# A change to a kernel

A Trainium2 kernel in raw Bass. Each change is traced through the code before it is run; then its result is given, and at the end why.

## The inputs

From the reference program:

~~~python
kernel_name = 'mk_flamingo_gated_d4_seqx_r8_60f9cd'
~~~

The reference program's inputs, by name, type and shape:

~~~text
x: float32 [16, 128, 256]
ctx_1024: float32 [16, 128, 128]
fside_BxSx2_0: float32 [16, 128, 2]
mask_BxS2_bf1: bool [16, 128]
g_xattn: float32 [4]
g_ffn: float32 [4]
L0_xattn_Wq: float32 [256, 256]
L0_xattn_Wkv: float32 [128, 512]
L0_xattn_Wout: float32 [256, 256]
L0_xattn_bout: float32 [256]
L0_ffn_w1: float32 [704, 256]
L0_ffn_w2: float32 [256, 704]
L0_ffn_w3: float32 [704, 256]
L1_xattn_Wq: float32 [256, 2048]
L1_xattn_Wk: float32 [128, 1024]
L1_xattn_Wv: float32 [128, 1024]
L1_xattn_Wo: float32 [2048, 256]
L1_ffn_ln1_w: float32 [256]
L1_ffn_ln2_w: float32 [256]
L1_ffn_Wq: float32 [256, 256]
L1_ffn_Wk: float32 [256, 256]
L1_ffn_Wv: float32 [256, 256]
L1_ffn_Wo: float32 [256, 256]
L1_ffn_A: float32 [256, 16]
L1_ffn_B: float32 [16, 1024]
L1_ffn_W_in_base: float32 [1024, 256]
L1_ffn_W_up_base: float32 [1024, 256]
L1_ffn_W_down: float32 [256, 1024]
L2_xattn_Wq: float32 [256, 2048]
L2_xattn_Wk: float32 [128, 2048]
L2_xattn_Wv: float32 [128, 2048]
L2_xattn_Wo: float32 [2048, 256]
L2_xattn_gq: float32 [128]
L2_xattn_gk: float32 [128]
L2_ffn_w_gate: float32 [1024, 256]
L2_ffn_w_up: float32 [1024, 256]
L2_ffn_w_down: float32 [256, 1024]
L3_xattn_Wq: float32 [256, 256]
L3_xattn_bq: float32 [256]
L3_xattn_Wk: float32 [128, 256]
L3_xattn_bk: float32 [256]
L3_xattn_Wv: float32 [128, 256]
L3_xattn_bv: float32 [256]
L3_xattn_Wkv_dca: float32 [128, 512]
L3_xattn_bkv_dca: float32 [512]
L3_xattn_qn_w: float32 [16]
L3_xattn_qn_b: float32 [16]
L3_xattn_kn_w: float32 [16]
L3_xattn_kn_b: float32 [16]
L3_xattn_kn_dca_w: float32 [16]
L3_xattn_kn_dca_b: float32 [16]
L3_xattn_Wo: float32 [256, 256]
L3_xattn_bo: float32 [256]
L3_ffn_router_w: float32 [256, 8]
L3_ffn_w1: float32 [8, 256, 1024]
L3_ffn_w2: float32 [8, 512, 256]
L3_ffn_w_gate: float32 [256, 1024]
L3_ffn_w_up: float32 [256, 1024]
L3_ffn_w_down: float32 [1024, 256]
~~~

## The kernel

This version passes the check below. Parts that the changes do not touch are left out, as marked.

~~~python
from contextlib import ExitStack
import numpy as np
import concourse.bass as bass
from concourse import mybir
ALU = mybir.AluOpType
ACT = mybir.ActivationFunctionType
F32 = mybir.dt.float32
BF16 = mybir.dt.bfloat16
F32R = mybir.dt.float32r
U8 = mybir.dt.uint8
I32 = mybir.dt.int32
AX = mybir.AxisListType.X
BATCH, TOK, DIM, CDIM = 16, 128, 256, 128
P = 128
KD = DIM // P
GROUP = 4
TURNS = BATCH // GROUP
GT = GROUP * TOK
HID0 = 704
HID0P = 768
# ... lines 21 to 24 left out
MAGIC = 12582912.0
# ... lines 26 to 28 left out
UH = 512
# ... lines 30 to 32 left out
TOPK = 2
SLOTS = (BATCH * TOK * TOPK - EXPERTS) // P + EXPERTS
LAYOUT = [
# ... lines 36 to 46 left out
WIDTH = [sum(c for _, c in part) for part in LAYOUT]
class Count:
    def __init__(self, sem):
        self.sem, self.base, self.per, self.turns = sem, 1, 0, 0
    def begin(self, per, turns=TURNS):
        self.base += self.per * self.turns
        self.per, self.turns = per, turns
    def at(self, i, n):
        return i * self.per + (self.base + n)
def build(nc, x_in, ctxT_in, ctx_in, pos_in, mrow_in, mcol_in, gates_in, weights, wo_in, modb_in, experts_in, rows_in, rows_out, out):
    with ExitStack() as ctx:
        def sb(name, shape, dt=F32):
            return ctx.enter_context(nc.sbuf_tensor(name, shape, dt))
        def count(name):
            return Count(ctx.enter_context(nc.semaphore(name)))
        X = sb("X", [P, BATCH, DIM])
        XNT = sb("XNT", [P, KD, BATCH * TOK])
        ROUTED = len(LAYOUT) - 1
        TG = sb("TG", [P, 8])
# ... lines 66 to 69 left out
        CAUSAL = sb("CAUSAL", [P, 2, P], BF16)
        ONES = sb("ONES", [P, P])
        ONESB = sb("ONESB", [1, P], BF16)
        MHALF = sb("MHALF", [P, 64])
        AQ = sb("AQ", [P, BATCH])
        RW = sb("RW", [P, BATCH, 2 + EXPERTS])
# ... lines 76 to 81 stand in the diff
        arenas = ExitStack()
        WREG = [arenas.enter_context(nc.sbuf_tensor(f"WREG{r}", [P, max(WIDTH[r:ROUTED:2])], F32)) for r in range(2)]
        PS = [ctx.enter_context(nc.psum_tensor(f"PS{b}", [P, 512], F32)) for b in range(8)]
        PSB = [b[:, :].bitcast(BF16) for b in PS]
        w_loaded = [count(f"w_loaded{s}") for s in range(len(LAYOUT))]
        inputs_loaded = count("inputs_loaded")
        ln_var, ln_power = count("ln_var"), count("ln_power")
        stored = count("stored")
        dve_step, act_step, pool_step = count("dve_step"), count("act_step"), count("pool_step")
        rstd_in, rstd_out = count("rstd_in"), count("rstd_out")
        xn_ready, xnT_ps, xnT_sb = count("xn_ready"), count("xnT_ps"), count("xnT_sb")
        copied = count("copied")
        ctx_loaded = count("ctx_loaded")
        qk_ps, v_ps, qk_pad, qkT_ps, qkT_sb, v_sb = (count(n) for n in ("qk_ps", "v_ps", "qk_pad", "qkT_ps", "qkT_sb", "v_sb"))
        s_ps, s_sub, p_exp, p_norm, pT_ps, pT_sb, av_ps = (count(n) for n in ("s_ps", "s_sub", "p_exp", "p_norm", "pT_ps", "pT_sb", "av_ps"))
        o_tok, oT_ps, oT_sb, out_ps, x_done = (count(n) for n in ("o_tok", "oT_ps", "oT_sb", "out_ps", "x_done"))
        gu_ps, silu_done, h_done, down_ps = (count(n) for n in ("gu_ps", "silu_done", "h_done", "down_ps"))
        sq_done = count("sq_done")
        p_sum = count("p_sum")
        av_sb, avT_ps, qk_read = count("av_sb"), count("avT_ps"), count("qk_read")
        gained, zeroed = count("gained"), count("zeroed")
# ... lines 103 to 108 stand in the diff
        raw_loaded = [count("raw_loaded0"), count("raw_loaded1")]
        q_ps, qT_sb, q_scaled, qT_ps = count("q_ps"), count("qT_sb"), count("q_scaled"), count("qT_ps")
        k_ps, k_sq, k_var, k_rstd, k_scaled, kT_ps, kT_sb = (count(n) for n in ("k_ps", "k_sq", "k_var", "k_rstd", "k_scaled", "kT_ps", "kT_sb"))
        ctx_hi, ctx_lo, wk_hi, wk_lo, wq_hi, wq_lo = (count(n) for n in ("ctx_hi", "ctx_lo", "wk_hi", "wk_lo", "wq_hi", "wq_lo"))
        def plain(name):
            return ctx.enter_context(nc.semaphore(name))
# ... lines 115 to 125 left out
        STEPS = 256
        scope = [None, 0]
        def tile(name, shape, dt=F32):
            return scope[0].enter_context(nc.sbuf_tensor(f"{name}_{scope[1]}", shape, dt))
        class Chain:
            def __init__(self, eng, cnt, i=0):
                self.eng, self.cnt, self.i, self.n = eng, cnt, i, 0
            def step(self, ins):
                self.n += 1
                ins.then_inc(self.cnt.sem, 1)
            def settle(self):
                self.eng.wait_ge(self.cnt.sem, self.cnt.at(self.i, self.n))
            def link(self, ins):
                self.step(ins)
                self.settle()
            def close(self):
                self.settle()
                self.eng.sem_inc(self.cnt.sem, STEPS - self.n)
        def w(s, name):
            at = 0
            for n, c in LAYOUT[s]:
                if n == name:
                    return WREG[s % 2][:, at:at + c]
                at += c
            raise KeyError(name)
        def wk(s, name, k):
            return w(s, name).rearrange("p (k n) -> p k n", k=k)
        def load_weights(sp, s):
            half = WIDTH[s] // 2
            for a, b in ((0, half), (half, WIDTH[s])):
                sp.dma_start(WREG[s % 2][:, a:b], weights[s][:, a:b]).then_inc(w_loaded[s].sem, 16)
        def begin(turns, **per):
            for name, n in per.items():
                named[name].begin(n, turns)
        def ln_stats(dve, ch, b, n, mine=()):
# ... lines 161 to 173 left out
            ch.settle()
            dve.tensor_scalar(LNV[:, bass.ds(b, n)], LNA[:, 0:n, 1], 1e-5, None, ALU.add).then_inc(ln_var.sem, 1)
            ch.step(dve.tensor_copy(LNM[:, bass.ds(b, n)], LNA[:, 0:n, 0]))
# ... lines 177 to 183 stand in the diff
                     out_ps=out_ps, x_done=x_done, gu_ps=gu_ps, silu_done=silu_done, h_done=h_done,
                     down_ps=down_ps, sq_done=sq_done, gained=gained, zeroed=zeroed, p_sum=p_sum, av_sb=av_sb, avT_ps=avT_ps, qk_read=qk_read, s_max=s_max, m_pad=m_pad, mT_ps=mT_ps, mT_sb=mT_sb,
# ... lines 186 to 189 left out
        def first_block():
# ... lines 191 to 194 left out
            turn = angles[:, 128:256].rearrange("p (c b f) -> p c b f", c=2, b=BATCH)
            pos = tile("pos", [P, BATCH, 2])[:, :, :]
            mcol8 = tile("mcol8", [P, BATCH], U8)[:, :]
            with nc.Block() as block:
                @block.sync
                def _(sp):
                    sp.dma_start(pos, pos_in).then_inc(inputs_loaded.sem, 16)
                    sp.dma_start(mcol8, mcol_in).then_inc(inputs_loaded.sem, 16)
                    sp.dma_start(gates[:, :], gates_in).then_inc(inputs_loaded.sem, 16)
                    for g in range(TURNS):
                        part = slice(g * GROUP, (g + 1) * GROUP)
                        sp.dma_start(X[:, part, :], x_in[:, part, :]).then_inc(x_loaded[g], 16)
                    load_weights(sp, 0)
                @block.gpsimd
                def _(pool):
# ... lines 210 to 215 left out
                    ch.step(pool.memset(ONES[:, :], 1.0))
                    ch.step(pool.memset(ONESB[:, :], 1.0))
# ... lines 218 to 223 stand in the diff
                    for m in (IDENT, IDENTB):
                        ch.step(pool.affine_select(out=m[:, :], in_=m[:, :], compare_op=ALU.not_equal, fill=1.0,
                                                   base=0, pattern=[[-1, P]], channel_multiplier=1))
                    for a, sign in enumerate((1, -1)):
# ... lines 228 to 233 left out
                def _(dve):
                    ch = Chain(dve, dve_step)
                    dve.wait_ge(inputs_loaded.sem, 16 * INPUTS)
                    for f, freq in enumerate((1.0, 10000.0 ** -0.5)):
                        for c in range(2):
                            dst = ang[:, c, :, :].rearrange("p b (a f) -> p b a f", f=2)[:, :, :, f]
# ... lines 240 to 248 left out
                    dve.sem_inc(s_sub.sem, 1)
# ... lines 250 to 252 left out
                    dve.wait_ge(p_exp.sem, p_exp.at(0, 1))
                    ch.close()
                @block.scalar
                def _(act):
                    act.wait_ge(s_sub.sem, s_sub.at(0, 1))
                    nc.scalar.activation(SINCOS[:, :, :, :], ang, ACT.Sin).then_inc(act_step.sem, 1)
# ... lines 259 to 265 stand in the diff
            XN = tile("xn", [P, BATCH, DIM]) if rows is None else rows
# ... lines 267 to 272 stand in the diff
                    def _(sp):
                        load_weights(sp, prefetch)
                if loads is not None:
                    block.sync(loads)
                @block.vector
                def _(dve):
# ... lines 279 to 281 left out
                    for b in range(BATCH):
                        if stats and b % GROUP == 0:
# ... lines 284 to 287 left out
                            dve.wait_ge(ln_power.sem, ln_power.at(0, b // GROUP + 1))
                        ins = dve.tensor_scalar(XN[:, b, :], X[:, b, :], LNM[:, b:b + 1], LNR[:, b:b + 1], ALU.subtract, ALU.mult)
                        if kind == "plain" and b % GROUP == GROUP - 1:
                            ins.then_inc(xn_ready.sem, 1)
                        elif kind != "plain":
                            ch.step(ins)
                    if rms:
                        ch.settle()
                        for b in range(BATCH):
                            if b >= 2:
                                dve.wait_ge(dve_step.sem, dve_step.at(0, BATCH + 2 * (b - 1)))
# ... lines 299 to 302 left out
                        ch.settle()
                        dve.tensor_scalar(var[:, :], aux[:, :], 1.0 / DIM, 1e-6, ALU.mult, ALU.add).then_inc(rstd_in.sem, 1)
                        dve.wait_ge(rstd_out.sem, rstd_out.at(0, 1))
                        for g in range(TURNS):
                            part = XN[:, g * GROUP:(g + 1) * GROUP, :]
# ... lines 308 to 313 stand in the diff
                        ch.step(dve.tensor_scalar(AQ[:, :], aux[:, :], 1.0 / 127.0, None, ALU.mult))
                        ch.link(dve.reciprocal(rinv[:, :], aux[:, :]))
                        ch.link(dve.tensor_scalar(rinv[:, :], rinv[:, :], 127.0, None, ALU.mult))
                        for b in range(BATCH):
                            ch.step(dve.tensor_scalar(XN[:, b, :], XN[:, b, :], rinv[:, b:b + 1], MAGIC, ALU.mult, ALU.add))
# ... lines 319 to 332 stand in the diff
                        pool.wait_ge(rstd_in.sem, rstd_in.at(0, 1))
# ... lines 334 to 339 stand in the diff
                            if g >= 2:
                                pe.wait_ge(xnT_sb.sem, xnT_sb.at(g - 2, k + 1))
                            for b in range(GROUP):
                                ins = pe.transpose(PS[2 * (g % 2) + k][:, b * P:(b + 1) * P],
                                                   XN[:, g * GROUP + b, k * P:(k + 1) * P], IDENT[:, :])
# ... lines 345 to 355 stand in the diff
            PER = P // SL
            NS = NH // 4
            MR = 3 * HD
            NM = 4 if seg else 2
            V = 64 if seg else 32
# ... lines 361 to 386 left out
            with nc.Block() as block:
# ... lines 388 to 417 left out
                if seg:
                    ORDER = ("score_t", "turn_max", "score", "turn_av", "attended", "rstd", "copy_x", "av", "add", "pad_max", "turn", "heads",
                             "turn_out", "out", "project", "pads", "squares", "value")
                elif causal:
                    ORDER = ("score_t", "turn_max", "score", "turn_av", "attended", "copy_x", "av", "add", "pad_max", "turn", "heads",
# ... lines 423 to 429 stand in the diff
                    if seg:
                        return part.rearrange("p h (a v) -> p h a v", a=2)[:, :, :, 0:HD]
# ... lines 432 to 457 left out
                def _(sp):
                    if not causal:
                        sp.wait_ge(pool_step.sem, pool_step.at(0, VINIT))
# ... lines 461 to 712 left out
                def _(dve):
# ... lines 714 to 853 left out
                    def attended(b, n, r):
# ... lines 855 to 858 left out
                        if seg:
                            O = AVT[:, :].rearrange("p (t a v) -> p t a v", a=2, v=V // 2)
# ... lines 861 to 871 left out
                        O = AVT[:, :].rearrange("p (a v) -> p a v", v=V)
# ... lines 873 to 1236 left out
        def normed_attention(s, tg):
            W, STEP = 2, 8
            turns = BATCH // W
            WT = W * TOK
# ... lines 1241 to 1305 left out
                def _(sp):
                    for i in range(turns):
                        if i >= 2:
                            sp.wait_ge(ctx_lo.sem, ctx_lo.at(i - 2, 1))
                            sp.wait_ge(copied.sem, copied.at(i - 2, 1))
                        if i:
                            sp.wait_ge(ctx_loaded.sem, ctx_loaded.at(i - 1, 16))
                            sp.wait_ge(raw_loaded[0].sem, raw_loaded[0].at(i - 1, 16))
                        sp.dma_start(CT[:, i % 2, :, :], ctxT_in[:, i * W:(i + 1) * W, :]).then_inc(ctx_loaded.sem, 16)
                        sp.dma_start(CR[:, i % 2, :, :], ctx_in[:, i * W:(i + 1) * W, :]).then_inc(raw_loaded[0].sem, 16)
                        if i == 1:
                            sp.wait_ge(v_ps.sem, v_ps.at(0, UNITS))
                            load_weights(sp, 5)
# ... lines 1319 to 1552 left out
        def ffn_block(s, kind, pairs, tg=None, MODT=None):
# ... lines 1554 to 1562 left out
            H = tile("H", [P, 2, GT])
            HHI, HLO = tile("HHI", [P, 2, GT], F32R), tile("HLO", [P, 2, GT], F32R)
            scale = tile("scale", [P, 2, BATCH]) if moe else None
# ... lines 1566 to 1597 left out
            with nc.Block() as block:
                if mod:
                    @block.sync
                    def _(sp):
                        sp.dma_start(modb[:, :], modb_in).then_inc(modb_loaded.sem, 16)
                if moe:
                    @block.sync
                    def _(sp):
                        with sp.Fori(1, pairs) as q:
                            for a in range(2):
                                sp.wait_ge(w_lo.sem, w_lo.at(0, 4 * q + (2 * a - 2)))
                                sp.dma_start(raw[a], experts_in[:, bass.ds(2 * q + (a - 2), 1), :].rearrange("p a n -> p (a n)"))\
                                    .then_inc(raw_loaded[a].sem, 16)
# ... lines 1611 to 1713 left out
                def _(dve):
# ... lines 1715 to 1729 left out
                    def hidden(ch, q, n):
                        dve.wait_ge(silu_done.sem, silu_done.at(q, n + 1))
                        h = H[:, n % 2, :]
                        ch.link(dve.tensor_tensor(h, h, PS[2 + n % 2][:, :], ALU.mult))
                        if n >= 2:
                            dve.wait_ge(down_ps.sem, down_ps.at(q, n - 1))
                        ch.link(dve.tensor_copy(HHI[:, n % 2, :], h))
                        dve.tensor_tensor(HLO[:, n % 2, :], h, HHI[:, n % 2, :].bitcast(F32), ALU.subtract).then_inc(h_done.sem, 1)
                    def combine(ch, q, t):
                        a, g = divmod(t, TURNS)
                        dve.wait_ge(down_ps.sem, down_ps.at(q, NF * (t + 1)))
                        dve.wait_ge(x_done.sem, x_done.at(q, t))
                        for b in range(GROUP):
                            xb = X[:, g * GROUP + b, :]
# ... lines 1744 to 1750 left out
                        ins.then_inc(x_done.sem, 1)
                    def stats(ch, q, t):
                        ln_stats(dve, ch, (t - TURNS) * GROUP, GROUP, [(x_done, x_done.at(q, t + 1))])
                    def pair(q):
                        ch = Chain(dve, dve_step, q)
                        if moe:
                            dve.wait_ge(x_done.sem, x_done.at(q, 0))
# ... lines 1758 to 1760 left out
                        for n in range(T * NF):
# ... lines 1762 to 1764 left out
                            if n % NF == NF - 1 and n // NF > TURNS:
                                stats(ch, q, n // NF - 1)
                        combine(ch, q, T - 1)
# ... lines 1768 to 1887 stand in the diff
                            if c == 0:
# ... lines 1889 to 1923 stand in the diff
            at_unit = [KD * EXPERTS + SLOTS, KD * EXPERTS + SLOTS + UNIT]
            NF = UH // P
            STEPS_U = TURNS * NF
            GU = KD * UH
            XN_SLOT, RAW_SLOT = EXPERTS - 3, EXPERTS - 1
# ... lines 1929 to 1948 left out
            def unit_gate_up(pe, X2, n):
                XHI, XLO = X2
                t, f = divmod(n, NF)
                if n >= 2:
                    pe.wait_ge(h_done.sem, h_done.at(0, n - 1))
# ... lines 1954 to 1960 left out
            def unit_down(pe, H2, n):
# ... lines 1962 to 1966 left out
                for b in range(GROUP):
                    bank = PS[4 + 2 * (t % 2) + b // 2]
                    tok = slice(b * TOK, (b + 1) * TOK)
# ... lines 1970 to 2018 left out
            def unit_tiles():
                X2 = tile("XHI", [P, 2, KD, GT], F32R), tile("XLO", [P, 2, KD, GT], F32R)
                H = tile("H", [P, 2, GT])
                H2 = tile("HHI", [P, 2, GT], F32R), tile("HLO", [P, 2, GT], F32R)
                return X2, H, H2
            def front_block():
# ... lines 2025 to 2042 left out
                raw = expert(RAW_SLOT)
                HALF = UNIT // 2
                with nc.Block() as block:
                    @block.sync
                    def _(sp):
                        sp.wait_ge(unit_lo, 2)
                        load_expert(sp, RAW_SLOT)
                        sp.wait_ge(scattered, 16 * TOPK * BATCH)
                        for e in range(XN_SLOT, RAW_SLOT):
                            load_expert(sp, e)
# ... lines 2053 to 2070 left out
                    @block.scalar
                    def _(act):
                        act.wait_ge(unit_loaded[0], 16)
                        act.copy(WHI[:, 0:HALF], raw[:, 0:HALF]).then_inc(unit_hi, 1)
                        unit_x_high(act, X2, 0)
                        act.copy(WHI[:, HALF:UNIT], raw[:, HALF:UNIT]).then_inc(unit_hi, 1)
                        act.wait_ge(quant_step.sem, 5)
                        act.activation(ex, ex, ACT.Exp).then_inc(p_exp.sem, 1)
                        unit_x_high(act, X2, 1)
                        for n in range(STEPS_U):
                            unit_silu(act, H, n)
                            if n % NF == 1 and 0 < n // NF < TURNS - 1:
                                unit_x_high(act, X2, n // NF + 1)
                    @block.gpsimd
                    def _(pool):
                        def low(j):
                            pool.wait_ge(unit_hi, j + 1)
                            cols = slice(j * HALF, (j + 1) * HALF)
                            pool.tensor_tensor(WLO[:, cols], raw[:, cols], WHI[:, cols].bitcast(F32), ALU.subtract).then_inc(unit_lo, 1)
# ... lines 2090 to 2155 left out
            def slots_block():
# ... lines 2157 to 2159 left out
                H, HT = tile("H", [P, 3, UH]), tile("HT", [P, 3, UH])
# ... lines 2161 to 2207 left out
                        def gate_up(i, c, off):
                            n = i * 6 + c
                            pe.wait_ge(slot_xT, n + 1)
                            if after(n, 2):
                                pe.wait_ge(slot_h, n - 1)
                            for which, (bank, done) in enumerate(((gate(c), slot_gate), (up(c), slot_up))):
                                for k in range(KD):
                                    ins = pe.matmul(bank[:, :], XT[:, c % 3, k, :], EXP[:, bass.ds(off + (which * GU + k * UH), UH)],
                                                    start=(k == 0), stop=(k == KD - 1))
                                ins.then_inc(done, 1)
                        def turn_hidden(i, c):
                            n = i * 6 + c
                            pe.wait_ge(slot_h, n + 1)
                            if after(n, 1):
                                pe.wait_ge(slot_hT, n)
                            for f in range(NF):
                                ins = pe.transpose(hidden_t[:, f * P:(f + 1) * P], H[:, c % 3, f * P:(f + 1) * P], IDENT[:, :])
                            ins.then_inc(slot_hT_ps, 1)
# ... lines 2226 to 2268 left out
                    def _(pool):
                        for j in range(2):
                            pool.wait_ge(unit_hi, j + 3)
                            cols = slice(j * HALF, (j + 1) * HALF)
                            pool.tensor_tensor(WLO[:, cols], RAW[:, cols], WHI[:, cols].bitcast(F32), ALU.subtract).then_inc(unit_lo, 1)
# ... lines 2274 to 2281 left out
                        def hidden(i, c):
                            n = i * 6 + c
                            dve.wait_ge(slot_silu, n + 1)
                            dve.wait_ge(slot_up, n + 1)
                            dve.tensor_tensor(H[:, c % 3, :], H[:, c % 3, :], up(c)[:, :], ALU.mult).then_inc(slot_h, 1)
# ... lines 2287 to 2302 left out
            def back_block():
# ... lines 2304 to 2306 left out
                with nc.Block() as block:
                    @block.sync
                    def _(sp):
                        for g in range(TURNS):
                            sp.wait_ge(group_done, g + 1)
                            part = slice(g * GROUP, (g + 1) * GROUP)
                            sp.dma_start(out[:, part, :], X[:, part, :]).then_inc(stored.sem, 16)
                        sp.wait_ge(stored.sem, 16 * TURNS)
                    @block.tensor
                    def _(pe):
                        pe.wait_ge(unit_lo, 4)
                        unit_steps(pe, X2, H2)
                    @block.scalar
                    def _(act):
                        for t in range(2):
                            unit_x_high(act, X2, t)
                        for n in range(STEPS_U):
                            unit_silu(act, H, n)
                            if n % NF == 1 and 0 < n // NF < TURNS - 1:
                                unit_x_high(act, X2, n // NF + 1)
# ... lines 2327 to 2341 left out
                    def _(dve):
                        ch = Chain(dve, dve_step)
                        def add_routed(j):
                            b, k = divmod(j, TOPK)
                            xb = X[:, b, :]
# ... lines 2347 to 2349 left out
                        for n in range(STEPS_U):
# ... lines 2351 to 2353 left out
                            if n >= 4:
                                lo, hi = (n - 4) * TOPK * BATCH // 12, (n - 3) * TOPK * BATCH // 12
                                ch.settle()
                                dve.wait_ge(x_done.sem, x_done.at(0, (n - 2) // NF))
# ... lines 2358 to 2365 left out
                        dve.wait_ge(x_done.sem, x_done.at(0, TURNS))
# ... lines 2367 to 2378 left out
        keep = []
        def modulation(first):
# ... lines 2381 to 2387 stand in the diff
            return load
# ... lines 2389 to 2396 stand in the diff
            lambda: small_attention(3, None, 16, 16, "causal", MODT=modulation(True)),
            lambda: ffn_block(3, "mod", 1, 5, MODT=modulation(False)),
            lambda: norm_block(None, loads=load_wo(1)),
            lambda: normed_attention(4, 2),
            lambda: norm_block(6, stats=True),
# ... lines 2402 to 2405 left out
        for n, part in enumerate(program):
# ... lines 2407 to 2413 left out
def rows(m):
# ... lines 2415 to 2424 left out
    for at in (0, 32, 64):
# ... lines 2426 to 2438 left out
def lay_out(i):
# ... lines 2440 to 2447 left out
    heads = lambda n: everywhere(np.tile(c(f"L3_xattn_{n}"), 16))
# ... lines 2449 to 2483 left out
    for s, parts in enumerate(lay_out(inputs)):
# ... lines 2485 to 2489 left out
    w1, w2 = np.asarray(inputs["L3_ffn_w1"]), np.asarray(inputs["L3_ffn_w2"])
# ... lines 2491 to 2499 left out
~~~

## The check

Each version is built for the chip and then run in the instruction-level simulator with its race detector on. The run must end, and the outputs must be finite and agree with the reference within bounds. A version can fail by a data race, a semaphore race, a deadlock, NaN or inf, wrong values, a read of memory that it has not written, or a refusal by the build. The simulator fills memory that was never written with NaN and refuses most reads of bytes that still belong to an earlier tile.

## Change 1, to the kernel above

~~~diff
--- before.py
+++ after.py
@@ -76,6 +76,7 @@
         STAT = sb("STAT", [P, 128])
         EARLIER = sb("EARLIER", [P, P])
         ZERO = sb("ZERO", [P, DIM])
+        SHIFT = sb("SHIFT", [P, 2])
         LNS, LNA = sb("LNS", [P, GROUP, 6]), sb("LNA", [P, GROUP, 2])
         HELD = sb("HELD", [P, 1])
         LNM, LNV, LNR = (sb(n, [P, BATCH]) for n in ("LNM", "LNV", "LNR"))
@@ -103,6 +104,7 @@
         s_max, m_pad, mT_ps, mT_sb, st_ps = (count(n) for n in ("s_max", "m_pad", "mT_ps", "mT_sb", "st_ps"))
         mask_loaded = count("mask_loaded")
         quant_step = count("quant_step")
+        w_abs, w_mean, w_step, w_round, w_clip = (count(n) for n in ("w_abs", "w_mean", "w_step", "w_round", "w_clip"))
         modb_loaded = count("modb_loaded")
         wo_loaded = [count("wo_loaded0"), count("wo_loaded1")]
         x_hi, x_lo, w_hi, w_lo = (count(n) for n in ("x_hi", "x_lo", "w_hi", "w_lo"))
@@ -177,7 +179,7 @@
         def ln_rstd(pool, at, b, n):
             pool.wait_ge(ln_var.sem, at)
             return pool.tensor_tensor(LNR[:, bass.ds(b, n)], LNV[:, bass.ds(b, n)], MHALF[:, 0:n], ALU.pow)
-        named = dict(ln_var=ln_var, ln_power=ln_power, dve_step=dve_step, act_step=act_step, pool_step=pool_step, rstd_in=rstd_in, rstd_out=rstd_out,
+        named = dict(w_abs=w_abs, w_mean=w_mean, w_step=w_step, w_round=w_round, w_clip=w_clip, ln_var=ln_var, ln_power=ln_power, dve_step=dve_step, act_step=act_step, pool_step=pool_step, rstd_in=rstd_in, rstd_out=rstd_out,
                      xn_ready=xn_ready, xnT_ps=xnT_ps, xnT_sb=xnT_sb, copied=copied, qk_ps=qk_ps, v_ps=v_ps,
                      qk_pad=qk_pad, qkT_ps=qkT_ps, qkT_sb=qkT_sb, v_sb=v_sb, s_ps=s_ps, s_sub=s_sub, p_exp=p_exp,
                      p_norm=p_norm, pT_ps=pT_ps, pT_sb=pT_sb, av_ps=av_ps, o_tok=o_tok, oT_ps=oT_ps, oT_sb=oT_sb,
@@ -218,6 +220,8 @@
                     ch.step(pool.memset(MHALF[:, :], -0.5))
                     ch.step(pool.memset(EARLIER[:, :], 1.0))
                     ch.step(pool.memset(ZERO[:, :], 0.0))
+                    ch.step(pool.memset(SHIFT[:, 0:1], MAGIC))
+                    ch.step(pool.memset(SHIFT[:, 1:2], -MAGIC))
                     ch.settle()
                     ch.step(pool.affine_select(out=EARLIER[:, :], in_=EARLIER[:, :], compare_op=ALU.is_gt, fill=0.0,
                                                base=0, pattern=[[1, P]], channel_multiplier=-1))
@@ -259,7 +263,7 @@
                     nc.scalar.activation(TG[:, :], gates[:, :], ACT.Tanh).then_inc(p_exp.sem, 1)
                     act.wait_ge(p_exp.sem, p_exp.at(0, 1))
                     act.sem_inc(act_step.sem, STEPS - 1)
-        def norm_block(prefetch, kind="plain", tg=None, rows=None, loads=None, stats=False):
+        def norm_block(prefetch, kind="plain", tg=None, rows=None, loads=None, stats=False, mine=None):
             rms, quant = kind == "rms", kind == "quant"
             begin(TURNS, xn_ready=1, xnT_ps=KD, xnT_sb=KD)
             begin(1, dve_step=STEPS, rstd_in=int(rms), rstd_out=int(rms), ln_var=TURNS * stats, ln_power=TURNS * stats)
@@ -267,6 +271,10 @@
             SQ = tile("sq", [P, 2, DIM]) if rms else None
             var, rstd, aux, rinv = (tile(n, [P, BATCH]) for n in ("var", "rstd", "aux", "rinv"))
             XQT = XNT[:, 0, :].bitcast(BF16).rearrange("p (k t) -> p k t", k=KD)
+            if quant:
+                begin(1, w_abs=1, w_mean=1, w_step=1, w_round=3, w_clip=3)
+                qs, WB, HQ, wsum, wmean, wstep = mine
+                parts = [(w(qs, n)[:, :], WB[:, lo:hi]) for n, lo, hi in QPARTS]
             with nc.Block() as block:
                 if prefetch is not None:
                     @block.sync
@@ -308,6 +316,9 @@
                             scale = rstd[:, g * GROUP:(g + 1) * GROUP].unsqueeze(2).broadcast_to([P, GROUP, DIM])
                             dve.tensor_tensor(part, part, scale, ALU.mult).then_inc(xn_ready.sem, 1)
                     if quant:
+                        dve.wait_ge(w_mean.sem, w_mean.at(0, 1))
+                        ch.link(dve.tensor_scalar(wmean, PS[7][:, 0:3], 1.0 / (HID0 * DIM), 1e-5, ALU.mult, ALU.max))
+                        dve.reciprocal(wstep, wmean).then_inc(w_step.sem, 1)
                         ch.settle()
                         ch.link(dve.tensor_reduce(aux[:, :], XN[:, :, :], AX, ALU.max, apply_absolute_value=True))
                         ch.link(dve.tensor_scalar(aux[:, :], aux[:, :], 1e-5, None, ALU.max))
@@ -319,14 +330,20 @@
                         ch.settle()
                         for g in range(TURNS):
                             part = XN[:, g * GROUP:(g + 1) * GROUP, :]
-                            ch.link(dve.tensor_scalar(part, part, MAGIC + 127.0, MAGIC - 128.0, ALU.min, ALU.max))
-                            dve.tensor_scalar(part, part, MAGIC, None, ALU.subtract).then_inc(xn_ready.sem, 1)
+                            dve.tensor_scalar(part, part, MAGIC + 127.0, MAGIC - 128.0, ALU.min, ALU.max).then_inc(xn_ready.sem, 1)
                     ch.close()
                 if stats:
                     @block.gpsimd
                     def _(pool):
                         for g in range(TURNS):
                             ln_rstd(pool, ln_var.at(0, g + 1), g * GROUP, GROUP).then_inc(ln_power.sem, 1)
+                elif quant:
+                    @block.gpsimd
+                    def _(pool):
+                        pool.memset(HQ[:, :, :], 0.0)
+                        for n, (raw, _) in enumerate(parts):
+                            pool.wait_ge(w_round.sem, w_round.at(0, n + 1))
+                            pool.tensor_scalar(raw, raw, MAGIC + 1.0, MAGIC - 1.0, ALU.min, ALU.max).then_inc(w_clip.sem, 1)
                 elif rms:
                     @block.gpsimd
                     def _(pool):
@@ -334,6 +351,9 @@
                         pool.tensor_tensor(rstd[:, :], var[:, :], MHALF[:, 0:BATCH], ALU.pow).then_inc(rstd_out.sem, 1)
                 @block.tensor
                 def _(pe):
+                    if quant:
+                        pe.wait_ge(w_abs.sem, w_abs.at(0, 1))
+                        pe.matmul(PS[7][:, 0:3], ONES[:, :], wsum, start=True, stop=True).then_inc(w_mean.sem, 1)
                     for g in range(TURNS):
                         pe.wait_ge(xn_ready.sem, xn_ready.at(g, 1))
                         for k in range(KD):
@@ -345,11 +365,25 @@
                             ins.then_inc(xnT_ps.sem, 1)
                 @block.scalar
                 def _(act):
-                    dst = XQT if quant else XNT
+                    if quant:
+                        act.wait_ge(w_loaded[qs].sem, 32)
+                        for n, (raw, whole) in enumerate(parts):
+                            ins = act.activation(whole, raw, ACT.Abs, accum_out=wsum[:, n:n + 1])
+                        ins.then_inc(w_abs.sem, 1)
+                        act.wait_ge(w_step.sem, w_step.at(0, 1))
+                        for n, (raw, _) in enumerate(parts):
+                            act.activation(raw, raw, ACT.Identity, scale=wstep[:, n:n + 1], bias=SHIFT[:, 0:1]).then_inc(w_round.sem, 1)
+                        for n, (raw, whole) in enumerate(parts):
+                            act.wait_ge(w_clip.sem, w_clip.at(0, n + 1))
+                            act.activation(whole, raw, ACT.Identity, bias=SHIFT[:, 1:2])
                     for g in range(TURNS):
                         for k in range(KD):
                             act.wait_ge(xnT_ps.sem, xnT_ps.at(g, k + 1))
-                            act.copy(dst[:, k, g * GT:(g + 1) * GT], PS[2 * (g % 2) + k][:, :]).then_inc(xnT_sb.sem, 1)
+                            src, mine_ = PS[2 * (g % 2) + k][:, :], slice(g * GT, (g + 1) * GT)
+                            if quant:
+                                act.activation(XQT[:, k, mine_], src, ACT.Identity, bias=SHIFT[:, 1:2]).then_inc(xnT_sb.sem, 1)
+                            else:
+                                act.copy(XNT[:, k, mine_], src).then_inc(xnT_sb.sem, 1)
         def small_attention(s, tg, NH, HD, kind, MODT=None):
             seg, causal = kind == "dca", kind == "causal"
             SL = 4 * HD
@@ -423,7 +457,7 @@
                              "turn_out", "out", "value", "project", "mod", "pads")
                 else:
                     TIMES["heads"] = 2
-                    ORDER = ("turn_max", "score", "score_t", "av", "turn_av", "attended", "copy_x", "add", "pad_max", "turn", "heads",
+                    ORDER = ("turn_max", "attended", "score", "score_t", "av", "turn_av", "copy_x", "add", "pad_max", "turn", "heads",
                              "turn_out", "out", "project", "value", "pads", "stats")
                 STAGES = [(name, TIMES.get(name, 1)) for name in ORDER]
                 def features(part):
@@ -1768,120 +1802,100 @@
                         stats(ch, q, T - 1)
                         ch.close()
                     all_pairs(dve, pair)
-        def quant_block(s, tg):
-            begin(TURNS, dve_step=STEPS, act_step=STEPS, copied=1, gu_ps=GROUP, silu_done=GROUP, h_done=GROUP,
-                  o_tok=GROUP, pT_ps=GROUP, pT_sb=GROUP, down_ps=GROUP, x_done=GROUP, rstd_in=1)
-            begin(1, s_ps=1, s_sub=1, gained=1, p_exp=1)
+        QPARTS = (("w1", 0, KD * HID0), ("w3", KD * HID0, 2 * KD * HID0), ("w2", 2 * KD * HID0, WIDTH[1]))
+        def quant_layer(s, tg, prefetch):
+            WB = tile("WB", [P, WIDTH[s]], BF16)
+            HQ = tile("HQ", [P, 2, HID0P], BF16)
+            wsum, wmean, wstep = STAT[:, 0:3], STAT[:, 4:7], STAT[:, 8:11]
+            norm_block(prefetch, "quant", mine=(s, WB, HQ, wsum, wmean, wstep))
+            quant_block(tg, WB, HQ, wmean)
+        def quant_block(tg, WB, HQ, wmean):
+            begin(1, dve_step=STEPS, act_step=STEPS, gu_ps=BATCH, silu_done=BATCH, h_done=BATCH,
+                  o_tok=BATCH, pT_ps=BATCH, pT_sb=BATCH, down_ps=BATCH, x_done=BATCH, rstd_in=1, p_exp=1)
             NCH = HID0P // P
-            WB = tile("WB", [P, WIDTH[s]], BF16)
-            XS = tile("XS", [P, KD, GT])
             w1 = WB[:, 0:KD * HID0].rearrange("p (k n) -> p k n", k=KD)
             w3 = WB[:, KD * HID0:2 * KD * HID0].rearrange("p (k n) -> p k n", k=KD)
             w2 = WB[:, 2 * KD * HID0:].rearrange("p (k n) -> p k n", k=NCH)
             XQT = XNT[:, 0, :].bitcast(BF16).rearrange("p (k t) -> p k t", k=KD)
-            XSB = XS[:, 0, :].bitcast(BF16).rearrange("p (k t) -> p k t", k=KD)
             SG = tile("SG", [P, 2, HID0])
             H, Y = tile("H", [P, HID0])[:, :], tile("Y", [P, HID0])[:, :]
-            HQ, HT = tile("HQ", [P, 2, HID0P], BF16), tile("HT", [P, 2, HID0P], BF16)
+            HT = tile("HT", [P, 2, HID0P], BF16)
+            cg, cu = tile("cg", [P, BATCH]), tile("cu", [P, BATCH])
             halves = ((0, 512), (512, HID0))
             def hidden_bank(b, which, c):
                 lo, hi = halves[c]
                 if c == 0:
                     return PS[3 * (b % 2) + which][:, 0:512]
                 return PS[3 * (b % 2) + 2][:, which * (hi - lo):(which + 1) * (hi - lo)]
-            wsum, wmean, wstep = STAT[:, 0:3], STAT[:, 4:7], STAT[:, 8:11]
-            cg, cu = STAT[:, 16:16 + GROUP], STAT[:, 24:24 + GROUP]
+            wgain = STAT[:, 12:13]
             hmax, hinv, hout = STAT[:, 32:33], STAT[:, 34:35], STAT[:, 36:38]
-            parts = (("w1", 0, KD * HID0), ("w3", KD * HID0, 2 * KD * HID0), ("w2", 2 * KD * HID0, WIDTH[s]))
             with nc.Block() as block:
                 @block.sync
                 def _(sp):
                     sp.dma_start(rows_in.rearrange("(n p) d -> p n d", p=P), ZERO[:, :].unsqueeze(1).broadcast_to([P, SLOTS, DIM]))\
                         .then_inc(rows_cleared, 16)
-                @block.gpsimd
-                def _(pool):
-                    with pool.Fori(0, TURNS) as i:
-                        pool.wait_ge(gu_ps.sem, gu_ps.at(i, 0))
-                        pool.tensor_copy(XSB[:, :, :], XQT[:, :, bass.ds(i * GT, GT)]).then_inc(copied.sem, 1)
                 @block.tensor
                 def _(pe):
-                    pe.wait_ge(s_ps.sem, s_ps.at(0, 1))
-                    pe.matmul(PS[7][:, 0:3], ONES[:, :], wsum, start=True, stop=True).then_inc(s_sub.sem, 1)
-                    pe.wait_ge(gained.sem, gained.at(0, 1))
-                    def gate_up(i, b):
+                    def gate_up(b):
                         if b >= 2:
-                            pe.wait_ge(h_done.sem, h_done.at(i, b - 1))
+                            pe.wait_ge(h_done.sem, h_done.at(0, b - 1))
                         tok = slice(b * TOK, (b + 1) * TOK)
                         for n, m in enumerate((w1, w3)):
                             for c, (lo, hi) in enumerate(halves):
                                 for k in range(KD):
-                                    ins = pe.matmul(hidden_bank(b, n, c), XSB[:, k, tok], m[:, k, lo:hi],
+                                    ins = pe.matmul(hidden_bank(b, n, c), XQT[:, k, tok], m[:, k, lo:hi],
                                                     start=(k == 0), stop=(k == KD - 1))
                         ins.then_inc(gu_ps.sem, 1)
-                    def turn_hidden(i, b):
-                        pe.wait_ge(o_tok.sem, o_tok.at(i, b + 1))
-                        pe.wait_ge(pT_sb.sem, pT_sb.at(i, b))
+                    def turn_hidden(b):
+                        pe.wait_ge(o_tok.sem, o_tok.at(0, b + 1))
+                        if b:
+                            pe.wait_ge(pT_sb.sem, pT_sb.at(0, b))
                         for c in range(NCH):
                             ins = pe.transpose(PSB[6][:, c * P:(c + 1) * P], HQ[:, b % 2, c * P:(c + 1) * P], IDENTB[:, :])
                         ins.then_inc(pT_ps.sem, 1)
-                    def project_down(i, b):
-                        pe.wait_ge(pT_sb.sem, pT_sb.at(i, b + 1))
-                        pe.wait_ge(x_done.sem, x_done.at(i, b))
+                    def project_down(b):
+                        pe.wait_ge(pT_sb.sem, pT_sb.at(0, b + 1))
+                        if b:
+                            pe.wait_ge(x_done.sem, x_done.at(0, b))
                         for c in range(NCH):
                             ins = pe.matmul(PS[7][:, 0:DIM], HT[:, b % 2, c * P:(c + 1) * P], w2[:, c, :],
                                             start=(c == 0), stop=(c == NCH - 1))
                         ins.then_inc(down_ps.sem, 1)
-                    with pe.Fori(0, TURNS) as i:
-                        pe.wait_ge(copied.sem, copied.at(i, 1))
-                        gate_up(i, 0)
-                        for b in range(GROUP):
-                            if b + 1 < GROUP:
-                                gate_up(i, b + 1)
-                            turn_hidden(i, b)
-                            project_down(i, b)
+                    gate_up(0)
+                    gate_up(1)
+                    for b in range(BATCH):
+                        if b + 2 < BATCH:
+                            gate_up(b + 2)
+                        turn_hidden(b)
+                        project_down(b)
                 @block.scalar
                 def _(act):
-                    with act.Fori(0, TURNS) as i:
-                        act.wait_ge(rstd_in.sem, rstd_in.at(i, 1))
-                        ch = Chain(act, act_step, i)
-                        def hidden_out(b):
-                            act.wait_ge(pT_ps.sem, pT_ps.at(i, b + 1))
-                            act.copy(HT[:, b % 2, :], PSB[6][:, 0:HID0P]).then_inc(pT_sb.sem, 1)
-                        for b in range(GROUP):
-                            act.wait_ge(gu_ps.sem, gu_ps.at(i, b + 1))
-                            for c, (lo, hi) in enumerate(halves):
-                                ins = act.activation(SG[:, b % 2, lo:hi], hidden_bank(b, 0, c), ACT.Silu, scale=cg[:, b:b + 1])
-                                if c == 0:
-                                    ch.step(ins)
-                            ins.then_inc(silu_done.sem, 1)
-                            if b:
-                                hidden_out(b - 1)
-                        hidden_out(GROUP - 1)
-                        ch.close()
+                    act.wait_ge(rstd_in.sem, rstd_in.at(0, 1))
+                    ch = Chain(act, act_step)
+                    def hidden_out(b):
+                        act.wait_ge(pT_ps.sem, pT_ps.at(0, b + 1))
+                        if b >= 2:
+                            act.wait_ge(down_ps.sem, down_ps.at(0, b - 1))
+                        act.copy(HT[:, b % 2, :], PSB[6][:, 0:HID0P]).then_inc(pT_sb.sem, 1)
+                    for b in range(BATCH):
+                        act.wait_ge(gu_ps.sem, gu_ps.at(0, b + 1))
+                        for c, (lo, hi) in enumerate(halves):
+                            ins = act.activation(SG[:, b % 2, lo:hi], hidden_bank(b, 0, c), ACT.Silu, scale=cg[:, b:b + 1])
+                            if c == 0:
+                                ch.step(ins)
+                        ins.then_inc(silu_done.sem, 1)
+                        if b:
+                            hidden_out(b - 1)
+                    hidden_out(BATCH - 1)
+                    ch.close()
                 @block.vector
                 def _(dve):
-                    dve.wait_ge(w_loaded[s].sem, 32)
-                    for n, (_, lo, hi) in enumerate(parts):
-                        ins = dve.tensor_reduce(wsum[:, n:n + 1], WREG[s % 2][:, lo:hi], AX, ALU.add, apply_absolute_value=True)
-                    ins.then_inc(s_ps.sem, 1)
-                    dve.wait_ge(s_sub.sem, s_sub.at(0, 1))
-                    ch = Chain(dve, p_exp)
-                    dve.tensor_scalar(wmean, PS[7][:, 0:3], 1.0 / (HID0 * DIM), 1e-5, ALU.mult, ALU.max).then_inc(quant_step.sem, 1)
-                    dve.wait_ge(quant_step.sem, 1)
-                    dve.reciprocal(wstep, wmean).then_inc(quant_step.sem, 1)
-                    dve.wait_ge(quant_step.sem, 2)
-                    for n, (_, lo, hi) in enumerate(parts):
-                        m = WREG[s % 2][:, lo:hi]
-                        ins = dve.tensor_scalar(m, m, wstep[:, n:n + 1], MAGIC, ALU.mult, ALU.add)
-                    ins.then_inc(quant_step.sem, 1)
-                    dve.wait_ge(quant_step.sem, 3)
-                    m = WREG[s % 2][:, 0:WIDTH[s]]
-                    dve.tensor_scalar(m, m, MAGIC + 1.0, MAGIC - 1.0, ALU.min, ALU.max).then_inc(quant_step.sem, 1)
-                    dve.memset(HQ[:, :, :], 0.0)
-                    dve.wait_ge(quant_step.sem, 4)
-                    dve.tensor_scalar(WB[:, :], m, MAGIC, None, ALU.subtract).then_inc(gained.sem, 1)
-                    def hidden(ch, i, b):
-                        dve.wait_ge(silu_done.sem, silu_done.at(i, b + 1))
+                    ch = Chain(dve, dve_step)
+                    ch.step(dve.tensor_scalar(cu[:, :], AQ[:, :], wmean[:, 1:2], None, ALU.mult))
+                    ch.step(dve.tensor_scalar(wgain, wmean[:, 2:3], TG[:, tg:tg + 1], None, ALU.mult))
+                    dve.tensor_scalar(cg[:, :], AQ[:, :], wmean[:, 0:1], None, ALU.mult).then_inc(rstd_in.sem, 1)
+                    def hidden(b):
+                        dve.wait_ge(silu_done.sem, silu_done.at(0, b + 1))
                         for c, (lo, hi) in enumerate(halves):
                             ins = dve.scalar_tensor_tensor(out=H[:, lo:hi], in0=hidden_bank(b, 1, c), scalar=cu[:, b:b + 1],
                                                            in1=SG[:, b % 2, lo:hi], op0=ALU.mult, op1=ALU.mult)
@@ -1889,35 +1903,26 @@
                                 ch.step(ins)
                         ins.then_inc(h_done.sem, 1)
                         ch.settle()
-                        dve.wait_ge(h_done.sem, h_done.at(i, b + 1))
+                        dve.wait_ge(h_done.sem, h_done.at(0, b + 1))
                         ch.link(dve.tensor_reduce(hmax, H, AX, ALU.max, apply_absolute_value=True))
-                        ch.link(dve.tensor_scalar(hmax, hmax, 1e-5, None, ALU.max))
-                        ch.step(dve.reciprocal(hinv, hmax))
-                        ch.step(dve.tensor_scalar(hout[:, b % 2:b % 2 + 1], hmax, 1.0 / 127.0, wmean[:, 2:3], ALU.mult, ALU.mult))
-                        ch.settle()
-                        ch.step(dve.tensor_scalar(hinv, hinv, 127.0, None, ALU.mult))
-                        ch.step(dve.tensor_scalar(hout[:, b % 2:b % 2 + 1], hout[:, b % 2:b % 2 + 1], TG[:, tg:tg + 1], None, ALU.mult))
-                        ch.settle()
+                        ch.link(dve.tensor_scalar(hmax, hmax, 1e-5, 1.0 / 127.0, ALU.max, ALU.mult))
+                        ch.step(dve.tensor_scalar(hout[:, b % 2:b % 2 + 1], hmax, wgain, None, ALU.mult))
+                        ch.link(dve.reciprocal(hinv, hmax))
                         ch.link(dve.tensor_scalar(Y, H, hinv, MAGIC, ALU.mult, ALU.add))
                         ch.link(dve.tensor_scalar(Y, Y, MAGIC + 127.0, MAGIC - 128.0, ALU.min, ALU.max))
                         if b >= 2:
-                            dve.wait_ge(pT_ps.sem, pT_ps.at(i, b - 1))
+                            dve.wait_ge(pT_ps.sem, pT_ps.at(0, b - 1))
                         dve.tensor_scalar(HQ[:, b % 2, 0:HID0], Y, MAGIC, None, ALU.subtract).then_inc(o_tok.sem, 1)
-                    def add_out(i, b):
-                        dve.wait_ge(down_ps.sem, down_ps.at(i, b + 1))
-                        xb = X[:, bass.ds(i * GROUP + b, 1), :].rearrange("p a d -> p (a d)")
-                        dve.scalar_tensor_tensor(out=xb, in0=PS[7][:, 0:DIM], scalar=hout[:, b % 2:b % 2 + 1], in1=xb,
+                    def add_out(b):
+                        dve.wait_ge(down_ps.sem, down_ps.at(0, b + 1))
+                        dve.scalar_tensor_tensor(out=X[:, b, :], in0=PS[7][:, 0:DIM], scalar=hout[:, b % 2:b % 2 + 1], in1=X[:, b, :],
                                                  op0=ALU.mult, op1=ALU.add).then_inc(x_done.sem, 1)
-                    with dve.Fori(0, TURNS) as i:
-                        ch = Chain(dve, dve_step, i)
-                        ch.step(dve.tensor_scalar(cu, AQ[:, bass.ds(i * GROUP, GROUP)], wmean[:, 1:2], None, ALU.mult))
-                        dve.tensor_scalar(cg, AQ[:, bass.ds(i * GROUP, GROUP)], wmean[:, 0:1], None, ALU.mult).then_inc(rstd_in.sem, 1)
-                        for b in range(GROUP):
-                            hidden(ch, i, b)
-                            if b:
-                                add_out(i, b - 1)
-                        add_out(i, GROUP - 1)
-                        ch.close()
+                    for b in range(BATCH):
+                        hidden(b)
+                        if b:
+                            add_out(b - 1)
+                    add_out(BATCH - 1)
+                    ch.close()
                     dve.sem_inc(p_exp.sem, 1)
         def routed_tail(s, tg):
             WT = weights[s]
@@ -2381,7 +2386,7 @@
             if first:
                 keep.append(held.enter_context(nc.sbuf_tensor("MODT", [MODK, BATCH * TOK], F32)))
             return keep[0]
-        MOD_END = 8
+        MOD_END = 7
         def load_wo(layer):
             def load(sp):
                 sp.dma_start(WREG[1][:, 0:16 * DIM], wo_in[layer]).then_inc(wo_loaded[layer].sem, 16)
@@ -2389,8 +2394,7 @@
         program = [
             lambda: norm_block(1),
             lambda: small_attention(0, 0, 32, 8, "rope"),
-            lambda: norm_block(2, "quant"),
-            lambda: quant_block(1, 4),
+            lambda: quant_layer(1, 4, 2),
             lambda: norm_block(None, loads=load_wo(0), stats=True),
             lambda: folded_attention(2, 1),
             lambda: norm_block(4, "rms", 5),
~~~

### Trace

1. The hunks in the diff's order:
   - A new SBUF tensor `SHIFT` [P, 2].
   - Five new counts `w_abs`, `w_mean`, `w_step`, `w_round`, `w_clip`, also entered in `named`.
   - Two Pool memsets fill `SHIFT` with MAGIC and -MAGIC.
   - `norm_block` gains `mine`. For `quant` it gets weight quantisation over ACT, PE (PS[7], columns 0:3), DVE and Pool, and it zeroes `HQ`. The MAGIC subtraction moves from DVE to the ACT evacuation of PS[0..3].
   - The rope `ORDER` moves `attended` forward.
   - `quant_layer` joins `norm_block` and `quant_block`. The latter drops `XS`, the Pool copy, the four weight steps on `quant_step` and the dynamic loops.
   - `MOD_END` goes from 8 to 7, and the program list loses one entry.

2. `SHIFT`: the memsets write columns 0:1 and 1:2 in the first block, followed by `ch.settle()`. The first reads are the ACT biases in `quant_layer`, the third program entry. Each is a [P, 1] fp32 SBUF pointer operand, which ACTIVATE takes. Closed by the end of that first block.

3. Weight statistics. ACT waits for `w_loaded[qs].sem` at 32, the two halves of 16 each. Three `ACT.Abs` activations write `WB` as scratch and `wsum` columns 0, 1 and 2; the last one increments `w_abs`. PE waits and runs the matmul into PS[7]. DVE waits for `w_mean`, links `wmean`, then increments `w_step` with the reciprocal. Does PS[7] collide with the transposes? Those use `PS[2 * (g % 2) + k]`, so banks 0 to 3. No.

4. Rounding and clipping. ACT waits for `w_step`, then writes `raw` in place as raw * wstep + MAGIC, one `w_round` increment per part. Pool waits `w_round.at(0, n + 1)`, clips in place and increments `w_clip`. ACT waits `w_clip.at(0, n + 1)` and writes `WB`. Each part has its own ordered handover, and Pool touches SBUF only. The scratch `WB` writes precede the final ones through w_abs, w_mean and w_step. `prefetch` is 2, which lands in `WREG[0]`, while set 1 lies in `WREG[1]`. No conflict.

5. Does removing the subtraction change values? DVE clips `part` between MAGIC-128 and MAGIC+127, PE transposes it in fp32, and ACT adds -MAGIC into bf16. Integers within ±128 are exact in bf16. The weights become -1, 0 or 1. Finite, and for the activations equal to the earlier form.

6. `quant_block`, PE and DVE order. `gate_up(0)` and `gate_up(1)` run freely. At b=0, `gate_up(2)` waits for h_done 1, from `hidden(0)`. Then `turn_hidden(0)` waits for o_tok 1 and `project_down(0)` for pT_sb 1. DVE runs hidden(0), hidden(1), add_out(0). hidden(1) needs silu 2, which needs gu_ps 2, given before the loop. No cycle there.
   - b=7: gate_up(9) waits for h_done 8, hidden(7). DVE issues hidden(7) before add_out(6), and hidden(7) needs gu_ps 8, already given, and pT_ps 6.
   - b=15: no gate_up remains; turn_hidden(15) needs o_tok 16, and add_out(15) needs down_ps 16. It drains.

7. Reuse in that block. `HT[b % 2]` is protected by `act.wait_ge(down_ps.sem, down_ps.at(0, b - 1))`. `SG[b % 2]` is protected because gu_ps b+1 follows h_done b-1. `HQ` is protected by pT_ps b-1.

   DVE steps are 2 + 7 * 16 = 114 and ACT steps are 16, both below 256, so `close` tops up legally. The Trainium skill warns that the DVE drain does not make a same-engine read-after-write safe. `cu` is read first after silu_done 1, which follows rstd_in, given by the later `cg` instruction. `wgain` is read after several settles.

8. The scale algebra: hmax becomes max(h, 1e-5)/127, hinv its reciprocal, and hout = hmax * wgain with wgain = wmean2 * TG. The same quantities as before.

9. Removed semaphores. `s_ps`, `s_sub`, `gained` and `copied` lose both their `begin` and their increments, so their bases stay consistent. `p_exp` keeps per 1 and one `sem_inc`. `quant_step` is different, since its waits are raw numbers. The removed block incremented it at `wmean`, `wstep`, the rounding and the clip, with raw waits 1, 2, 3 and 4. It therefore entered at 0 and left at 4.

10. Who else waits on `quant_step`? `front_block` still has `act.wait_ge(quant_step.sem, 5)` before `act.activation(ex, ex, ACT.Exp).then_inc(p_exp.sem, 1)`. In the passing code the value 4 was already there, so 5 was met by the first further increment. No hunk touches `front_block` or adds a `quant_step` increment. The new code counts on `w_*` instead.

11. Could `front_block` supply five increments itself? The incrementing lines (2053 to 2070 and 2090 to 2155) are left out. If five preceded the exponential, the wait for 5 would already have passed in the original after the first of them, with `ex` perhaps unfinished, and the passing code could have raced. The number 5 fits exactly one producing increment on top of 4. Further increments that depend on the exponential cannot arrive before it. So the semaphore reaches 1 and ACT waits on.

12. Consequence: ACT stops before the Exp, `p_exp` is not raised, and the later `unit_x_high(act, X2, 1)` and every `unit_silu` on that queue never issue. The `gate_up`/`silu`/`hidden` chain of the unit stalls behind it, and the block cannot end.

13. Remaining places. `MOD_END` 7: the ffn "mod" entry was index 8 and is now 7, consistent. Tile names in the joined scope (xn, var, rstd, aux, rinv, WB, HQ, SG, H, Y, HT, cg, cu) do not repeat. The joined scope adds `xn`, 16 KiB, and drops `XS`; the total cannot be formed. The new rope order rests on stage bodies that are left out.

14. Weighing: the quantisation handovers and the unrolled loop close. The certain fault on every schedule is the raw wait for 5 in `front_block`, whose four earlier increments were removed with the old weight code. The forecast is a hang with ACT waiting on `quant_step`. A residual doubt lies only in the unseen increments.

Verdict before the run: it deadlocks (chance of passing: 5 in 100).

### Result

The version deadlocked.

~~~text
DeadlockException: Deadlock detected!
simulate(): machine quiescent with 47 timeline(s) still parked — deadlock:
  core 0 I-28154: parked on SemWait { wait: SyncWait { sync_type: semaphore, id: 202, ant_name: Some("scattered"), wait_mode: sem_ge_imm, wait_value: Some(512), wait_reg: None }, receive_overhead_ns: 0 }
  core 0 I-28236: parked on SemWait { wait: SyncWait { sync_type: semaphore, id: 142, ant_name: Some("h_done"), wait_mode: sem_ge_imm, wait_value: Some(82), wait_reg: None }, receive_overhead_ns: 29 }
  core 0 I-28639: parked on SemWait { wait: SyncWait { sync_type: semaphore, id: 157, ant_name: Some("quant_step"), wait_mode: sem_ge_imm, wait_value: Some(5), wait_reg: None }, receive_overhead_ns: 8 }
~~~

## Trying a fix

Steps 9 to 12 found it: `quant_step` id 157 is parked at wait_value 5 in `front_block`, the four earlier increments removed. The `scattered` 512 and `h_done` 82 waits are likely downstream. Restoring the four keeps every left-out raw number valid.

~~~diff
--- before.py
+++ after.py
@@ -1925,4 +1925,5 @@
                     ch.close()
                     dve.sem_inc(p_exp.sem, 1)
+                    dve.sem_inc(quant_step.sem, 4)
         def routed_tail(s, tg):
             WT = weights[s]
~~~

`quant_block` again leaves `quant_step` at 4, so the next producing increment meets the wait for 5 and the exponential runs. Nothing waits on it in the new quantisation code, and the block end stands between this addition and `front_block`. No space is added. The remaining risk is a fault hidden behind the hang, chiefly output bounds after the fused rounding of the weights, or a race in the tail. Chance of passing: 87 in 100.

The patched version passed the check.

The run confirms that four increments more on `quant_step` meet the wait for 5, and the check finds no second fault behind the hang; the patched version was not run on a chip. The patch cures the fault and gives up no overlap or part of the change that the code shows. No other printed wait on `quant_step` survives the change.

## Why change 1 failed

The deciding rule comes from the code: a wait for at least 5 never passes on a semaphore that stops short of 5. Before the change, the four increments of the old weight code protected this wait, so that one more increment could meet it. A chip would likely hang too, since the Trainium skill's page Debugging Trainium Hangs lists unsatisfiable semaphore waits as a cause.

The trace in hindsight. The forecast was right. Step 9 decided it by counting the four removed increments, and step 10 found the raw wait for 5 that survives. Step 11 rested on left-out lines: it inferred a single remaining increment from the number 5. The first run shows that 5 is not reached without the four, and the patched version's pass shows that at least one increment still comes from left-out lines. Step 13 left the space total and the rope order open; the patched version keeps both and passes, which settles them for the check.

To carry over. When a change removes increments of a semaphore, search the whole kernel for waits on it with raw numbers, and recount each against the increments that remain.
